# A change to a kernel

A Trainium2 kernel in raw Bass. Each change is traced through the code before it is run; then its result is given, and at the end why.

## The inputs

From the reference program:

~~~python
kernel_name = 'mk_gnn_preln_d4_gnn_r8_4fb028'
~~~

The reference program's inputs, by name, type and shape:

~~~text
x: float32 [6250, 256]
src: int32 [106250]
dst: int32 [106250]
edge_type_8: int32 [106250]
L0_gnn_W: float32 [256, 512]
L0_gnn_b: float32 [256]
L1_gnn_W_rel: float32 [8, 256, 256]
L1_gnn_W_root: float32 [256, 256]
L1_gnn_bias: float32 [256]
L1_gnn_ln_gamma: float32 [256]
L1_gnn_ln_beta: float32 [256]
L2_gnn_W: float32 [4, 256, 64]
L2_gnn_att: float32 [4, 128]
L3_gnn_W_pre: float32 [256, 256]
L3_gnn_b_pre: float32 [256]
L3_gnn_alpha_pre: float32 [256]
L3_gnn_W_mp: float32 [256, 256]
L3_gnn_b_mp: float32 [256]
L3_gnn_alpha_mp: float32 [256]
L3_gnn_W_post: float32 [256, 256]
L3_gnn_b_post: float32 [256]
~~~

## The kernel

This version passes the check below. Parts that the changes do not touch are left out, as marked.

~~~python
import concourse.bass as bass
from concourse import mybir
from contextlib import ExitStack
FP32 = mybir.dt.float32
BF16 = mybir.dt.bfloat16
I32 = mybir.dt.int32
ALU = mybir.AluOpType
ACT = mybir.ActivationFunctionType
AX = mybir.AxisListType
N, D, E = 6250, 256, 106250
R, H, F = 8, 4, 64
P = 128
NT = 50
NP = NT * P
RT = 49
# ... lines 16 to 34 left out
def wait(eng, sem, value):
    if isinstance(value, int) and value <= 0:
        return
    eng.wait_ge(sem, value)
class Chain:
    def __init__(self, eng, sem, base=0):
        self.eng, self.sem, self.base, self.n = eng, sem, base, 0
    def __call__(self, ins):
        self.n += 1
        ins.then_inc(self.sem, 1)
        self.eng.wait_ge(self.sem, self.base + self.n)
def build(nc, A, out):
    top = ExitStack()
    with top:
        def dram(name, shape, dt=FP32):
            return nc.dram_tensor(name, shape, dt).ap()
        dst_d = dram("dst_d", (CH, P))
        src_d = dram("src_d", (CH, P))
        rel_d = dram("rel_d", (CH, P))
        wgt_d = dram("wgt_d", (CH, P))
        item_gdst_d = dram("item_gdst_d", (ITEMS, P))
        item_ldst_d = dram("item_ldst_d", (ITEMS, P), BF16)
        link_d = dram("link_d", (ITEMS, P + 3))
        pack_d = dram("pack_d", (CH, P), I32)
        item_d = dram("item_d", (3, IG * P))
# ... lines 60 to 66 stand in the diff
        Hh = sb("Hh", [P, NT, D])
        ident = sb("ident", [P, P])
        iota = sb("iota", [P, P])
        item_dst = sb("item_dst", [P, IG * P])
        item_src = sb("item_src", [P, IG * P], I32)
        item_tile = sb("item_tile", [1, (RT + 1) * TS], I32)
        turn_tile = sb("turn_tile", [1, (RT + 3) * 4], I32)
        eps_c = sb("eps_c", [P, 1])
        one_c = sb("one_c", [P, 1])
        node = sb("node", [P, NT])
        last_dst = sb("last_dst", [P, NT], I32)
        stats = sb("stats", [P, NT, 6])
        rstd, nmr = sb("rstd", [P, NT]), sb("nmr", [P, NT])
        till_2 = top.enter_context(ExitStack())
        look_tile = sb("look_tile", [1, RT * LT], I32, ctx=till_2)
        ed_sb = sb("ed_sb", [P, NT * (H + 1)], ctx=till_2)
        till_1 = till_2.enter_context(ExitStack())
        item_rel = sb("item_rel", [P, IG * P], I32, ctx=till_1)
        item_wgt = sb("item_wgt", [P, IG * P], ctx=till_1)
        item_chunk = sb("item_chunk", [P, IG], I32, ctx=till_1)
        env = dict(locals())
        with Sums(env, "r0", D) as _:
            env["R0"] = env["sums"][:, :, :].rearrange("p t d -> p (t d)")
            last_edges(env)
        layer0(env)
        with Sums(env, "b1"):
            layer1_tables(env)
            layer1_sums(env)
# ... lines 95 to 104 stand in the diff
        self.nc, self.name, self.ctx, self.sems = nc, name, ExitStack(), []
    def __enter__(self):
        return self
    def __exit__(self, *a):
        self.ctx.close()
        self.nc.clear_and_free_semaphores(self.sems)
        self.nc.all_engine_barrier()
    def sb(self, name, shape, dt=FP32):
        return self.ctx.enter_context(self.nc.sbuf_tensor(f"{self.name}_{name}", shape, dt))
    def ps(self, name, shape, dt=FP32):
        return self.ctx.enter_context(self.nc.psum_tensor(f"{self.name}_{name}", shape, dt))
    def sem(self, name):
        self.sems.append(self.nc.alloc_semaphore(f"{self.name}_{name}"))
        return self.sems[-1]
def scan_view(d):
    return d.rearrange("c e -> (c e)").rearrange("(p f) -> p f", p=P)
KC = 30
GR = CH // KC + 1
NCOL = GR * KC
GB = 10
LB = 7
def last_edges(env):
    nc, A, X, Hh = env["nc"], env["A"], env["X"], env["Hh"]
    ident = env["ident"]
    banks = -(-GR // GB)
    with Phase(nc, "le") as ph:
        nlo, scale = ph.sb("nlo", [P, P], BF16), ph.sb("scale", [P, KC, 2], BF16)
# ... lines 132 to 135 left out
        ends = Hh[:, :, :].rearrange("p t d -> p (t d)")
        di, si = (ends[:, i * CH:(i + 1) * CH].bitcast(I32) for i in range(2))
        big, at = env["R0"][:, :], [0]
        def scratch(words):
            at[0] += words
            return big[:, at[0] - words:at[0]]
# ... lines 142 to 152 left out
        pt = [ph.ps(f"pt{i}", [P, 512]) for i in range(2)]
        pp = [ph.ps(f"pp{i}", [P, 512]) for i in range(banks)]
        ld, rd, unit, link, cst, cv, tr, dv, cols = (ph.sem(n) for n in (
            "ld", "padded", "identity", "pool_link", "const", "floats", "transposed", "dve", "columns"))
        el, fill, xl, packed, kept = (ph.sem(n) for n in ("ends_in", "filled", "x_in", "packed", "pack_stored"))
        eq, lo_s, hi_s, mm = (ph.sem(n) for n in ("equal", "lo_ready", "hi_ready", "sums"))
        ready, found, st, hn, put = (ph.sem(n) for n in ("chunks", "found", "stats", "rows_done", "put"))
        gat = [ph.sem(f"gathered{i}") for i in range(2)]
        sc = Scales(env, ph)
        batches = [(a, min(a + LB, RT)) for a in range(0, RT, LB)]
        CONST = 4 + KC
        with nc.Block() as block:
            @block.sync
            def _(sp):
                sp.wait_ge(rd, 1)
                full, rest = (LB - 1) * P, CH - 1 - (LB - 1) * P
                sp.dma_start(rw[:, 0:LB - 1, :], A["src"][0:full * P].rearrange("(g p f) -> p g f", p=P, f=P))\
                    .then_inc(ld, 16)
                sp.dma_start(rw[0:rest, LB - 1, :], A["src"][full * P:(CH - 1) * P].rearrange("(p f) -> p f", f=P))\
                    .then_inc(ld, 16)
                sp.dma_start(rw[rest:rest + 1, LB - 1, 0:E - (CH - 1) * P],
                             A["src"][(CH - 1) * P:E].rearrange("(a f) -> a f", a=1)).then_inc(ld, 16)
                sp.wait_ge(fill, 3)
                whole = FULLP * CH
                for t, name in ((di, "dst"), (si, "src")):
                    for a, b in EVEN:
                        sp.dma_start(t[a:b, :], A[name][a * CH:b * CH].rearrange("(p f) -> p f", f=CH)).then_inc(el, 16)
                    sp.dma_start(t[FULLP:FULLP + 1, 0:REST], A[name][whole:E].rearrange("(a f) -> a f", a=1))\
                        .then_inc(el, 16)
                for c in range(0, RT - 1, 12):
                    sp.dma_start(X[:, c:c + 12, :], A["x"][c * P:(c + 12) * P, :].rearrange("(t p) d -> p t d", p=P))\
                        .then_inc(xl, 16)
                sp.dma_start(X[0:LAST, RT - 1, :], A["x"][(RT - 1) * P:N, :]).then_inc(xl, 16)
                pack = env["pack_d"].rearrange("c e -> (c e)")
                sp.dma_start(pack[E:EP].rearrange("(a f) -> a f", a=1), X[P - 1:P, RT, 0:EP - E].bitcast(I32))\
# ... lines 188 to 193 left out
                for c in range(0, NT, 10):
                    sp.wait_ge(hn, c + 10)
                    sp.dma_start(env["h_d"][c * P:(c + 10) * P, :].rearrange("(t p) d -> p t d", p=P),
                                 Hh[:, c:c + 10, :]).then_inc(put, 16)
                sp.wait_ge(put, 80)
            @block.gpsimd
            def _(pool):
                chain = Chain(pool, link)
                chain(pool.memset(ident[:, :], 0.0))
                pool.affine_select(out=ident[:, :], in_=ident[:, :], compare_op=ALU.not_equal, fill=1.0,
                                   base=0, pattern=[[-1, P]], channel_multiplier=1).then_inc(unit, 1)
                pool.memset(X[:, RT - 1:NT, :], 0.0).then_inc(fill, 1)
                pool.memset(di, 0).then_inc(fill, 1)
                pool.memset(si, 0).then_inc(fill, 1)
                for k in range(KC):
                    pool.memset(scale[:, k, :], 2.0 ** (8 * (k + 1) - 127)).then_inc(cst, 1)
# ... lines 210 to 213 left out
                pool.memset(env["eps_c"][:, :], EPS).then_inc(cst, 1)
                pool.wait_ge(ready, 1)
# ... lines 216 to 223 left out
            def _(v):
                chain = Chain(v, dv)
                v.memset(rw[:, LB - 1, :], int(PADDST)).then_inc(rd, 1)
                v.wait_ge(ld, 48)
# ... lines 228 to 238 left out
                def one_hots(j):
# ... lines 240 to 242 left out
                    shape = [P, KC, NT // 2, 2]
                    v.tensor_tensor(hit[:, b, :, :].rearrange("p k (n e) -> p k n e", e=2),
                                    pairs(nlo[:, 0:NT]).unsqueeze(1).to_broadcast(shape),
                                    hi[:, s, :].unsqueeze(2).to_broadcast(shape), ALU.is_equal).then_inc(eq, 1)
                    full = [P, KC, P // 2, 2]
                    v.tensor_tensor(ohl[:, b, :, :].rearrange("p k (n e) -> p k n e", e=2),
                                    pairs(nlo[:, :]).unsqueeze(1).to_broadcast(full),
                                    lo[:, s, :].unsqueeze(2).to_broadcast(full), ALU.is_equal).then_inc(lo_s, 1)
                    v.wait_ge(eq, j + 1)
                    v.tensor_tensor(ohh[:, b, :, :].rearrange("p k (n e) -> p k n e", e=2),
                                    hit[:, b, :, :].rearrange("p k (n e) -> p k n e", e=2),
                                    scale[:, :, :].unsqueeze(2).to_broadcast(shape), ALU.mult).then_inc(hi_s, 1)
# ... lines 255 to 278 left out
                v.sem_inc(ready, 1)
                chain(v.tensor_scalar(none[:, :], T[:, :], 0.0, float(N), ALU.is_equal, ALU.mult))
                def find(n, a, b):
# ... lines 282 to 285 left out
                    v.sem_inc(found, 1)
# ... lines 287 to 294 left out
                for n, (a, b) in enumerate(batches):
                    for t in range(done, min(NT, done + (20 if n == 0 else 10))):
                        v.bn_stats(tile_of(env["stats"], t), tile_of(X, t)).then_inc(st, 1)
                        done = t + 1
                    if n == 4:
                        v.wait_ge(st, NT)
# ... lines 301 to 305 left out
            def _(act):
                act.wait_ge(cst, CONST + 1)
                sc.act(act)
                act.wait_ge(kept, 64)
                for t in range(NT):
                    normed(env, act, tile_of(Hh, t), t).then_inc(hn, 1)
            @block.tensor
            def _(pe):
                pe.wait_ge(unit, 1)
                pe.wait_ge(cv, 1)
                for g in range(LB):
                    last = pe.transpose(pt[g // 4][:, g % 4 * P:(g % 4 + 1) * P], rf[:, g, :], ident[:, :])
                    if g in (3, LB - 1):
                        last.then_inc(tr, 1)
                for j in range(GR):
                    b, c = j % 2, j % GB * NT
                    pe.wait_ge(lo_s, j + 1)
                    pe.wait_ge(hi_s, j + 1)
                    for k in range(KC):
                        last = pe.matmul(pp[j // GB][:, c:c + NT], ohl[:, b, k, :], ohh[:, b, k, :], start=(k == 0),
                                         stop=(k == KC - 1))
                    last.then_inc(mm, 1)
class Scales:
    def __init__(self, env, ph):
        self.env = env
        self.var, self.mean, self.dif, self.std = (ph.sb(n, [P, NT]) for n in ("var", "mean", "dif", "std"))
        self.summed, self.rooted, self.link, self.ready = (
            ph.sem(n) for n in ("var_ready", "root_ready", "scales_link", "scales_ready"))
    def dve(self, v):
        s, c = self.env["stats"], Chain(v, self.link)
        rstd, nmr = self.env["rstd"], self.env["nmr"]
        c(v.tensor_tensor(self.mean[:, :], s[:, :, 1], s[:, :, 4], ALU.add))
        c(v.tensor_tensor(self.dif[:, :], s[:, :, 1], s[:, :, 4], ALU.subtract))
        c(v.tensor_tensor(self.var[:, :], s[:, :, 2], s[:, :, 5], ALU.add))
        c(v.scalar_tensor_tensor(out=self.dif[:, :], in0=self.dif[:, :], scalar=0.25, in1=self.dif[:, :],
                                 op0=ALU.mult, op1=ALU.mult))
        v.scalar_tensor_tensor(out=self.var[:, :], in0=self.var[:, :], scalar=1.0 / D, in1=self.dif[:, :],
                               op0=ALU.mult, op1=ALU.add).then_inc(self.summed, 1)
        v.wait_ge(self.rooted, 1)
        c(v.reciprocal(rstd[:, :], self.std[:, :]))
        c(v.scalar_tensor_tensor(out=nmr[:, :], in0=self.mean[:, :], scalar=-0.5, in1=rstd[:, :],
                                 op0=ALU.mult, op1=ALU.mult))
        v.sem_inc(self.ready, 1)
    def act(self, act):
        act.wait_ge(self.summed, 1)
        act.activation(self.std[:, :], self.var[:, :], ACT.Sqrt, bias=self.env["eps_c"][:, 0:1])\
            .then_inc(self.rooted, 1)
        act.wait_ge(self.ready, 1)
def normed(env, act, out, t):
    return act.activation(out, tile_of(env["X"], t), ACT.Relu, bias=env["nmr"][:, bass.ds(t, 1)],
                          scale=env["rstd"][:, bass.ds(t, 1)])
def tile_of(a, t):
    return a[:, bass.ds(t, 1), :].rearrange("p a d -> p (a d)")
def flat(ap):
    return ap.rearrange("p k q -> p (k q)")
def load_rows(sp, sem, pairs):
    for t, a in pairs:
        sp.dma_start(t, a.rearrange("(a n) -> a n", a=1).partition_broadcast(P)).then_inc(sem, 16)
# ... lines 364 to 371 left out
class Dense:
    def __init__(self, env, name, width, kt=2, un=2):
        self.env, self.nc, self.kt, self.width, self.un = env, env["nc"], kt, width, un
        self.ph = ph = Phase(env["nc"], name)
        self.rows = ph.sb("rows", [P, 2, kt, P])
        self.rowsT = ph.sb("rowsT", [P, 2, kt, P])
        self.psT = [ph.ps(f"psT{i}", [P, kt, P]) for i in range(2)]
        self.psO = [ph.ps(f"psO{i}", [P, width]) for i in range(2)]
        self.rows_ready, self.transposed, self.copied, self.products, self.taken, self.mid_done, self.link = (
            ph.sem(n) for n in ("rows_ready", "transposed", "copied", "products", "taken", "mid_done", "link"))
    def turns(self, engine, step):
        un, n = self.un, NT // self.un
        def body(j, last=False):
# ... lines 385 to 390 left out
    def pe(self, pe, weights):
        ident = self.env["ident"]
        def transpose(a):
            pe.wait_ge(self.rows_ready, a.t + 1)
            wait(pe, self.copied, a.t - 1)
            for k in range(self.kt):
                last = pe.transpose(self.psT[a.u][:, k, :], self.rows[:, a.u, k, :], ident[:, :])
            last.then_inc(self.transposed, 1)
        def product(a):
# ... lines 400 to 432 left out
    def dve(self, v, pre, post, npre, npost, end=None, nend=0):
# ... lines 434 to 464 left out
GL = 5
def tile_stores(d, sp, parts):
    with sp.Fori(0, NT // 2) as j:
        for u in range(2):
            t = 2 * j + u
            sp.wait_ge(d.taken, t + 1)
            for slots, sems, target in parts:
                sp.dma_start(target(t), slots[:, u, :]).then_inc(sems[u], 16)
    for _, sems, _ in parts:
        for s in sems:
            sp.wait_ge(s, 16 * NT // 2)
def relation_weights(env):
    return env["Hh"][:, 0:2 * R, :].rearrange("p (k t) d -> p k (t d)", k=2)
def layer0(env):
    nc, A, X, Hh = env["nc"], env["A"], env["X"], env["Hh"]
    d = Dense(env, "l0", D, kt=4, un=2 * GL)
    with d.ph as ph:
        wn = ph.sb("wn", [P, 2, 4, P])
        wT = ph.sb("wT", [P, 4, D])
        bias = ph.sb("bias", [P, D])
# ... lines 485 to 488 left out
        ld, wt, wc, nr, go = (ph.sem(n) for n in ("loaded", "w_transposed", "w_copied", "ring", "go"))
        turn, next_w = ph.sem("turn"), ph.sem("next_weights")
        sc = Scales(env, ph)
        gs = [ph.sem(f"gathered{i}") for i in range(2 * GL)]
        with nc.Block() as block:
            @block.sync
            def _(sp):
                for a in range(2):
                    sp.dma_start(wn[:, a, :, :], A["L0_gnn_W"][a * P:(a + 1) * P, :].rearrange("p (k q) -> p k q", q=P))\
                        .then_inc(ld, 16)
                load_rows(sp, ld, [(bias[:, :], A["L0_gnn_b"])])
                sp.wait_ge(d.rows_ready, 2 * R)
                for r in range(R):
                    sp.dma_start(relation_weights(env)[:, :, r * D:(r + 1) * D],
                                 A["L1_gnn_W_rel"][r, :, :].rearrange("(k p) o -> p k o", p=P)).then_inc(next_w, 16)
                sp.wait_ge(next_w, 16 * R)
            @block.vector
            def _(v):
# ... lines 507 to 510 left out
                def pre(a, c):
# ... lines 512 to 515 left out
                def post(a, c):
                    t, u, h = a.t, a.u, a.h
                    c(v.tensor_tensor(res[:, u, :], d.psO[u][:, :], bias[:, :], ALU.add))
                    c(v.tensor_tensor(tile_of(X, t), tile_of(X, t), res[:, u, :], ALU.add))
                    v.sem_inc(turn, 1)
                    return v.bn_stats(tile_of(env["stats"], t), tile_of(X, t))
# ... lines 522 to 525 left out
            def _(pe):
                pe.wait_ge(ld, 48)
                for a in range(2):
                    wait(pe, wc, a)
                    for k in range(4):
                        last = pe.transpose(pw[:, k, :], wn[:, a, k, :], env["ident"][:, :])
                    last.then_inc(wt, 1)
                pe.wait_ge(wc, 2)
                d.pe(pe, lambda k: wT[:, k, :])
            @block.scalar
            def _(act):
                d.act(act)
                sc.act(act)
# ... lines 539 to 556 left out
def scan_parts(env, ph):
    words = env["sums"][:, :, :].rearrange("p t d -> p (t d)")
# ... lines 559 to 614 left out
def layer1_tables(env):
    nc, A = env["nc"], env["A"]
    q = R // 2
    ident, iota = env["ident"], env["iota"]
    with Phase(nc, "t1") as ph:
        words = env["Hh"][:, :, :].rearrange("p t d -> p (t d)")
# ... lines 621 to 625 left out
        rows, rowsT = ph.sb("rows", [P, 2, 2, P]), ph.sb("rowsT", [P, 2, 2, P])
        o = ph.sb("o", [P, 2, q * D])
        psT = [ph.ps(f"psT{i}", [P, 512]) for i in range(2)]
        psO = [ph.ps(f"psO{i}", [P, q * D]) for i in range(2)]
        pb = [ph.ps(f"pb{i}", [P, 512]) for i in range(2)]
        bias = ph.sb("bias", [P, D])
        ready, trn, cpy = ph.sem("rows_ready"), ph.sem("transposed"), ph.sem("copied")
# ... lines 633 to 635 left out
        st = [ph.sem(f"stored{i}") for i in range(2)]
# ... lines 637 to 659 left out
        near_d, links, put_k, fin, put_w, gat_w, lows, put_l, tr, cp = (ph.sem(n) for n in (
# ... lines 661 to 663 left out
        with nc.Block() as block:
# ... lines 665 to 747 left out
                pool.tensor_copy(env["sums"][:, :, :], bias[:, :].unsqueeze(1).to_broadcast([P, NT, D]))\
# ... lines 749 to 881 left out
            def _(pe):
                def transpose(t):
                    u = t % 2
                    pe.wait_ge(ready, t + 1)
                    wait(pe, cpy, t - 1)
                    for k in range(2):
                        last = pe.transpose(psT[u][:, k * P:(k + 1) * P], rows[:, u, k, :], ident[:, :])
                    last.then_inc(trn, 1)
                def product(t, s):
# ... lines 891 to 938 left out
            def _(act):
                def norm(t):
                    wait(act, trn, t - 1)
                    normed(env, act, flat(rows[:, t % 2, :, :]), t).then_inc(ready, 1)
                def copy(t):
                    act.wait_ge(trn, t + 1)
                    wait(act, mm[1], t - 1)
                    act.copy(flat(rowsT[:, t % 2, :, :]), psT[t % 2][:, 0:2 * P]).then_inc(cpy, 1)
                def half(t, s):
# ... lines 948 to 962 left out
WZ = H * (F + 1)
# ... lines 964 to 967 left out
NA = 4
# ... lines 969 to 985 left out
def attention(env):
    nc, sums = env["nc"], env["sums"]
    W = 3 * H
    with Phase(nc, "at") as ph:
# ... lines 990 to 1002 left out
        fd, fe, one = ph.sb("fd", [1, H]), ph.sb("fe", [1, H]), ph.sb("one", [1, P])
        noh, fac = ph.sb("noh", [P, 1]), ph.sb("fac", [P, H])
        tmp = ph.sb("tmp", [P, NA, P])
# ... lines 1006 to 1008 left out
        ps = [ph.ps(f"ps{i}", [P, 512]) for i in range(NA)]
# ... lines 1010 to 1015 left out
        const, past, go, staged, cols, link, selected, looked, scored, turned, ev_in = (ph.sem(n) for n in (
# ... lines 1017 to 1021 left out
        shifted, exps, turned_back, factors_out, apart, built, scaled, products, added = (ph.sem(n) for n in (
# ... lines 1023 to 1028 left out
        with nc.Block() as block:
            @block.gpsimd
            def _(pool):
                pool.iota(pidx[:, :], pattern=[[0, 1]], base=0, channel_multiplier=1,
                          allow_small_or_imprecise_dtypes=True).then_inc(const, 1)
                pool.wait_ge(const, CONST)
                def step(g, b, n):
                    pool.wait_ge(staged, g + 1)
                    pool.sem_inc(go, 1)
                    for m in range(U // Q):
                        wait(pool, scaled, U // Q * (g - 2) + m + 1)
                        pool.sem_inc(go, 1)
                        for k in range(m * Q, (m + 1) * Q):
                            pool.indirect_dma_start(out=G[:, b, k, :], out_offset=None, in_=env["z_t"][:, :],
                                                    in_offset=bass.IndirectOffsetOnAxis(ap=r_idx[:, b, k:k + 1], axis=0))\
                                .then_inc(gs[b], 16)
                groups(pool, step)
            @block.sync
            def _(sp):
                flat_dst = env["item_ldst_d"].rearrange("c e -> (c e)").rearrange("(a n) -> a n", a=1)
                def load(g, b):
                    sp.dma_start(drow[:, b, :], flat_dst[:, bass.ds(g * U * P, U * P)].partition_broadcast(P))\
                        .then_inc(rl[b], 16)
                    for h in range(H):
                        sp.dma_start(lk[h * U:(h + 1) * U, b, :], env["link_d"][bass.ds(g * U, U), :]).then_inc(rl[b], 16)
                def step(g, b, n):
                    if more(g, 2):
                        sp.wait_ge(shifted, g + 1)
                        load(g + 2, b)
                load(0, 0)
                load(1, 1)
                groups(sp, step)
            @block.scalar
            def _(act):
# ... lines 1063 to 1068 left out
                def distance(i, k, b):
                    wait(act, built, i - NA + 1)
                    act.activation(tmp[:, slot(k, b), :], env["iota"][:, :], ACT.Abs, bias=r_dst[:, b, k:k + 1],
                                   scale=-1.0).then_inc(apart, 1)
                def select(i, k, b):
                    act.wait_ge(apart, i + 1)
                    wait(act, products, i - NW + 1)
                    act.activation(S[:, k % NW, :], tmp[:, slot(k, b), :], ACT.Relu, bias=env["one_c"][:, 0:1],
                                   scale=-1.0).then_inc(built, 1)
# ... lines 1078 to 1115 left out
            def _(v):
# ... lines 1117 to 1135 left out
                def scale(i, k, b):
# ... lines 1137 to 1241 left out
            def _(pe):
                ident = env["ident"]
# ... lines 1244 to 1255 left out
                def turn(g):
                    pe.wait_ge(scored, g + 1)
                    wait(pe, factors_out, g)
                    pe.sem_inc(past, 1)
                    pe.transpose(turned_e, flat(e[:, :, :]), ident[:, :]).then_inc(turned, 1)
# ... lines 1261 to 1316 left out
class Sums:
    def __init__(self, env, name, width=D):
        self.env, self.name, self.width, self.ctx = env, name, width, ExitStack()
    def __enter__(self):
        self.env["sums"] = self.ctx.enter_context(
            self.env["nc"].sbuf_tensor(f"{self.name}_sums", [P, NT, self.width], FP32))
        return self
    def __exit__(self, *a):
        self.ctx.close()
NS = 6
NB = 3
# ... lines 1328 to 1331 left out
class Turns:
    def __init__(self, env, ph, table, idx, weighted, G=None):
        self.env, self.nc, self.table, self.idx, self.weighted = env, env["nc"], table, idx, weighted
# ... lines 1335 to 1338 left out
        self.ps = [ph.ps(f"ps{i}", [P, D]) for i in range(NS)]
        self.staged, self.go, self.built, self.products, self.added = (
            ph.sem(n) for n in ("staged", "go", "selections", "products", "added"))
# ... lines 1342 to 1383 left out
        to = tile_of(self.env["sums"], tile)
        v.tensor_tensor(to, to, self.ps[k % NS][:, :], ALU.add).then_inc(self.added, 1)
    def product(self, pe, g, k):
# ... lines 1387 to 1392 left out
def layer1_sums(env):
    nc, A, X, sums = env["nc"], env["A"], env["X"], env["sums"]
    W = D + 2 * H
    with Phase(nc, "a1") as ph:
        m = Turns(env, ph, env["rel_t"], env["item_rel"], True, env["Hh"][:, 0:U, :])
        w1, w2 = ph.sb("w1", [P, 2, D]), ph.sb("w2", [P, 2, W])
        att, pr = ph.sb("att", [P, H, 2 * F]), ph.sb("pr", [P, 2, D])
        gam, bet = ph.sb("gam", [P, D]), ph.sb("bet", [P, D])
        h, rowsT = ph.sb("h", [P, NB, D]), ph.sb("rowsT", [P, 2, P])
# ... lines 1402 to 1404 left out
        h2, rowsT2 = ph.sb("h2", [P, D]), ph.sb("rowsT2", [P, 2, P])
        o = ph.sb("o", [P, NB, WR])
        psT, psO = ph.ps("psT", [P, 512]), ph.ps("psO", [P, 512])
        ld, wr, ones, link, turn = (ph.sem(n) for n in ("loaded", "weights", "ones", "link", "turn"))
# ... lines 1409 to 1411 left out
        normed2, turned2, copied2, product2, out = (ph.sem(n) for n in (
            "next_normed", "next_turned", "next_copied", "next_products", "z_ready"))
        st = [ph.sem(f"stored{i}") for i in range(NB)]
        heads = lambda ap, n=F: ap.rearrange("p (h f) -> p h f", f=n)
        with nc.Block() as block:
            @block.gpsimd
            def _(pool):
                m.groups(pool, lambda g, n: m.gather(pool, g, n))
# ... lines 1420 to 1437 left out
            def _(act):
                def root_rows(g, n, t):
                    wait(act, updated, g - NB + 1)
                    act.activation(h[:, n, :], tile_of(X, t), ACT.Relu, bias=env["nmr"][:, bass.ds(t, 1)],
                                   scale=env["rstd"][:, bass.ds(t, 1)]).then_inc(normed1, 1)
                def root_copy(g):
                    act.wait_ge(turned1, g + 1)
                    wait(act, root, g)
                    act.copy(flat(rowsT[:, :, :]), psT[:, 0:D]).then_inc(copied1, 1)
# ... lines 1447 to 1449 left out
                def deviations(g):
                    act.wait_ge(var1, g + 1)
                    act.activation(mv1[:, 3:4], mv1[:, 1:2], ACT.Sqrt, bias=env["eps_c"][:, 0:1]).then_inc(root1, 1)
                    act.wait_ge(var2, g + 1)
                    act.activation(mv2[:, 4:5], mv2[:, 1:2], ACT.Sqrt, bias=env["eps_c"][:, 0:1]).then_inc(root2, 1)
                def next_rows(g, t):
                    act.wait_ge(updated, g + 1)
                    wait(act, turned2, g)
                    act.activation(h2[:, :], tile_of(X, t), ACT.Relu, bias=mv2[:, 3:4], scale=mv2[:, 2:3])\
                        .then_inc(normed2, 1)
                    act.wait_ge(turned2, g + 1)
                    wait(act, product2, g)
                    act.copy(flat(rowsT2[:, :, :]), psT[:, 0:D]).then_inc(copied2, 1)
                def z_rows(g, n, t, later):
                    act.wait_ge(product2, g + 1)
                    wait(act, st[n], 16 * later)
                    act.copy(heads(o[:, n, 0:WZ], F + 1)[:, :, 0:F], heads(psO[:, 0:D]))
                    act.copy(env["ed_sb"][:, bass.ds(t * (H + 1), H)], psO[:, D + H:W])
                    act.copy(o[:, n, WZ:WR], psO[:, D:D + H]).then_inc(out, 1)
# ... lines 1469 to 1501 left out
            def _(v):
                CN = 8
                def conv_rows(g, t):
                    v.wait_ge(root, g + 1)
                    v.wait_ge(added, U * (g + 1))
                    v.tensor_tensor(cv[:, :], tile_of(sums, t), psO[:, 0:D], ALU.add).then_inc(conv, 1)
                def hidden(g, n):
# ... lines 1509 to 1511 left out
                    v.sem_inc(turn, 1)
                    c(v.bn_stats(st1[:, :], y[:, :]))
                    v.sem_inc(turn, 1)
                    v.bn_aggr(mv1[:, 0:2], st1[:, :]).then_inc(var1, 1)
                def update(g, t):
# ... lines 1517 to 1526 left out
                    v.sem_inc(turn, 1)
                    c(v.bn_stats(st2[:, :], x))
                    v.sem_inc(turn, 1)
                    v.bn_aggr(mv2[:, 0:2], st2[:, :]).then_inc(var2, 1)
                def next_scales(g):
# ... lines 1532 to 1534 left out
                    v.scalar_tensor_tensor(out=mv2[:, 3:4], in0=mv2[:, 0:1], scalar=-1.0, in1=mv2[:, 2:3],
                                           op0=ALU.mult, op1=ALU.mult).then_inc(updated, 1)
                    assert c.n == CN - 7
                added = m.added
# ... lines 1539 to 1556 left out
                v.wait_ge(ld, 128)
# ... lines 1558 to 1573 left out
            def _(pe):
                ident = env["ident"]
                def transpose(rows, ps, sem):
                    for k in range(2):
                        last = pe.transpose(ps[:, k * P:(k + 1) * P], rows[:, k * P:(k + 1) * P], ident[:, :])
                    last.then_inc(sem, 1)
# ... lines 1580 to 1589 left out
                def turn_next(g, last):
                    pe.wait_ge(normed2, g + 1)
                    pe.wait_ge(copied1, last + 1)
                    wait(pe, copied2, g)
                    transpose(h2, psT, turned2)
                def next_product(g):
                    pe.wait_ge(copied2, g + 1)
# ... lines 1597 to 1599 left out
                    last.then_inc(product2, 1)
# ... lines 1601 to 1612 left out
                pe.wait_ge(ld, 128)
# ... lines 1614 to 1618 left out
def layer3_sums(env):
    nc, A, X, Hh, sums = env["nc"], env["A"], env["X"], env["Hh"], env["sums"]
    with Phase(nc, "a3") as ph:
        m = Turns(env, ph, env["m_t"], env["item_src"], False)
        w, b, one = ph.sb("w", [P, 2, D]), ph.sb("b", [1, D]), ph.sb("one", [1, P])
        alpha, r, h2 = ph.sb("alpha", [P, D]), ph.sb("r", [P, D]), ph.sb("h2", [P, D])
        rowsT, o = ph.sb("rowsT", [P, 2, P]), ph.sb("o", [P, NB, D])
        psT, psO = ph.ps("psT", [P, 512]), ph.ps("psO", [P, 512])
        ld, ones, link = ph.sem("loaded"), ph.sem("ones"), ph.sem("link")
        rows, turned, copied, product, out = (ph.sem(n) for n in (
            "rows_ready", "rows_turned", "rows_copied", "products_out", "out_ready"))
        st, tail = [ph.sem(f"stored{i}") for i in range(NB)], [ph.sem(f"stored_last{i}") for i in range(NB)]
        with nc.Block() as block:
            @block.gpsimd
            def _(pool):
                m.groups(pool, lambda g, n: m.gather(pool, g, n))
            @block.sync
            def _(sp):
                sp.dma_start(w[:, :, :], A["L3_gnn_W_post"].rearrange("(k p) o -> p k o", p=P)).then_inc(ld, 16)
                load_rows(sp, ld, [(alpha[:, :], A["L3_gnn_alpha_mp"])])
                sp.dma_start(b[:, :], A["L3_gnn_b_post"].rearrange("(a n) -> a n", a=1)).then_inc(ld, 16)
                def step(g, n):
                    low = sp.value_load(env["turn_tile"][0:1, bass.ds(4 * g + 4 + 3, 1)], min_val=0, max_val=RT - 2)
                    t = sp.value_load(env["turn_tile"][0:1, bass.ds(4 * g + 2, 1)], min_val=0, max_val=RT - 1)
                    sp.wait_ge(out, g + 1)
                    sp.dma_start(env["out"][bass.ds(low * P, P), :], o[:, n, :], cond=t < RT - 1).then_inc(st[n], 16)
# ... lines 1645 to 1647 left out
                for n in range(NB):
                    sp.wait_ge(st[n], 16 * len(range(n, RT, NB)))
                    sp.wait_ge(tail[n], 16 * len(range(n, RT, NB)))
            @block.scalar
            def _(act):
                def copy(g):
                    act.wait_ge(turned, g + 1)
                    wait(act, product, g)
                    act.copy(flat(rowsT[:, :, :]), psT[:, 0:D]).then_inc(copied, 1)
                def step(g, n):
                    m.stage(act, g + 2, (n + 2) % NB)
                    if not (isinstance(g, int) and g == 0):
                        copy(g - 1)
                for g in range(2):
                    m.stage(act, g, g)
                step(0, 0)
                with act.Fori(0, (RT - 4) // NB) as j:
                    for n in range(NB):
                        step(NB * j + n + 1, (n + 1) % NB)
                for g in range(RT - 3, RT):
                    step(g, g % NB)
                copy(RT - 1)
            @block.vector
            def _(v):
                def rows_in(g, t):
                    c = Chain(v, link, 2 * g)
                    v.wait_ge(m.added, U * (g + 1))
                    wait(v, turned, g)
                    c(prelu(v, c, r[:, :], tile_of(sums, t), alpha[:, :], r[:, :]))
                    v.tensor_tensor(h2[:, :], tile_of(Hh, t), r[:, :], ALU.add).then_inc(rows, 1)
                def rows_out(g, n, t, later):
                    v.wait_ge(product, g + 1)
                    wait(v, st[n], 16 * later)
                    wait(v, tail[n], 16 * later)
                    v.scalar_tensor_tensor(out=o[:, n, :], in0=psO[:, 0:D], scalar=0.0, in1=tile_of(X, t),
# ... lines 1683 to 1695 left out
                v.memset(one[:, :], 1.0).then_inc(ones, 1)
                v.wait_ge(ld, 48)
                for g in range(4):
                    step(g, g % NB, 0)
                with v.Fori(0, (RT - 4) // NB) as j:
# ... lines 1701 to 1708 left out
            def _(pe):
                def turn(g):
                    pe.wait_ge(rows, g + 1)
                    wait(pe, copied, g)
                    for k in range(2):
                        last = pe.transpose(psT[:, k * P:(k + 1) * P], h2[:, k * P:(k + 1) * P], env["ident"][:, :])
                    last.then_inc(turned, 1)
                def last_product(g):
                    pe.wait_ge(copied, g + 1)
                    wait(pe, out, g)
                    pe.matmul(psO[:, 0:D], one[:, :], b[:, :], start=True, stop=False)
                    for k in range(2):
                        last = pe.matmul(psO[:, 0:D], rowsT[:, k, :], w[:, k, :], start=False, stop=(k == 1))
                    last.then_inc(product, 1)
                def step(g, n):
                    late = not (isinstance(g, int) and g == 0)
                    for k in range(U):
                        m.product(pe, g, k)
                        if late and k == 8:
                            turn(g - 1)
                        if late and k == 11:
                            last_product(g - 1)
                pe.wait_ge(ld, 48)
                pe.wait_ge(ones, 1)
# ... lines 1733 to 1830 stand in the diff
def kernel(**inputs):
    import numpy as _np
    import concourse.bacc as _bacc
    from concourse import mybir as _mybir
    from concourse.bass_utils import run_bass_kernel_spmd as _run
    nc = _bacc.Bacc("TRN2", target_bir_lowering=False, num_devices=1)
    arrays, args = {}, {}
    for name in _INS:
        a = _np.ascontiguousarray(inputs[name])
        arrays[f"in_{name}"] = a
        args[name] = nc.dram_tensor(f"in_{name}", a.shape, _mybir.dt.from_np(a.dtype), kind="ExternalInput").ap()
    out = nc.dram_tensor("out_x", (N, D), _mybir.dt.float32, kind="ExternalOutput").ap()
    build(nc, args, out)
    r = _run(nc, [arrays], core_ids=[0])
    return r.results[0]["out_x"]
~~~

## The check

Each version is built for the chip and then run in the instruction-level simulator with its race detector on. The run must end, and the outputs must be finite and agree with the reference within bounds. A version can fail by a data race, a semaphore race, a deadlock, NaN or inf, wrong values, a read of memory that it has not written, or a refusal by the build. The simulator fills memory that was never written with NaN and refuses most reads of bytes that still belong to an earlier tile. The race detector takes semaphore waits and drains, with what follows from them, as order. Queue order serves between TensorE's matmuls and transposes, except in the row-tile case below; on another engine it does not order a compute instruction's write after an earlier compute instruction's read, whatever the distance. It also counts as data races, when nothing orders them, two engines on one PSUM bank and 32-partition quadrant, reads included; two matmuls from different row tiles of one tiling mode into one bank and quadrant; and two Pool instructions in which different Q7 cores both read or both write the same 16 partitions, the cores being counted from each operand's start partition. A wait on an engine's compute instruction covers its earlier compute instructions. Most reads of SBUF or PSUM bytes last written under another tensor's name are refused, padding included.

## Change 1, to the kernel above

~~~diff
--- before.py
+++ after.py
@@ -60,7 +60,7 @@
         h_d = dram("h_d", (NP, D))
         rel_t = dram("rel_t", (RT * P * R, D))
         z_t = dram("z_t", (RT * P, H * (F + 1) + H))
-        m_t = dram("m_t", (NP, D))
+        m_t = dram("m_t", (RT * P, D))
         def sb(name, shape, dt=FP32, ctx=top):
             return ctx.enter_context(nc.sbuf_tensor(name, shape, dt))
         X = sb("X", [P, NT, D])
@@ -95,10 +95,9 @@
         till_1.close()
         with Sums(env, "b2", WZ):
             attention(env)
-            add_attention(env)
-        till_2.close()
-        with Sums(env, "b3"):
             layer3_tables(env)
+            env["sums"] = env["sums"][:, :, :].rearrange("p t d -> p (t d)")[:, 0:NT * D].rearrange(
+                "p (t d) -> p t d", d=D)
             layer3_sums(env)
 class Phase:
     def __init__(self, nc, name):
@@ -1733,98 +1732,186 @@
                 m.groups(pe, step)
                 turn(RT - 1)
                 last_product(RT - 1)
-def add_attention(env):
-    nc, X = env["nc"], env["X"]
-    with Phase(nc, "aa") as ph:
-        den, rec, o = ph.sb("den", [P, GL, H]), ph.sb("rec", [P, GL, H]), ph.sb("o", [P, GL, D])
-        link, turn, fin = ph.sem("link"), ph.sem("turn"), ph.sem("stats_in")
-        sc = Scales(env, ph)
-        with nc.Block() as block:
-            @block.vector
-            def _(v):
-                with v.Fori(0, NT // GL) as n:
-                    gh = env["sums"][:, bass.ds(GL * n, GL), :].rearrange("p t (h f) -> p t h f", h=H)
-                    c = Chain(v, link, 8 * n)
-                    c(v.tensor_scalar(den[:, :, :], gh[:, :, :, F], 0.0, None, ALU.is_le))
-                    c(v.tensor_tensor(den[:, :, :], den[:, :, :], gh[:, :, :, F], ALU.add))
-                    c(v.reciprocal(rec[:, :, :], den[:, :, :]))
-                    for h in range(H):
-                        v.tensor_tensor(o[:, :, h * F:(h + 1) * F], gh[:, :, h, 0:F],
-                                        rec[:, :, h:h + 1].to_broadcast([P, GL, F]), ALU.mult).then_inc(link, 1)
-                    v.wait_ge(link, 8 * n + 7)
-                    xg = X[:, bass.ds(GL * n, GL), :]
-                    v.tensor_tensor(xg, xg, o[:, :, :], ALU.add).then_inc(link, 1)
-                    v.wait_ge(link, 8 * n + 8)
-                    v.sem_inc(turn, 1)
-                    for k in range(GL):
-                        v.bn_stats(tile_of(env["stats"], GL * n + k), tile_of(X, GL * n + k)).then_inc(fin, 1)
-                v.wait_ge(fin, NT)
-                sc.dve(v)
-            @block.scalar
-            def _(act):
-                sc.act(act)
 def prelu(v, c, out, x, alpha, tmp):
     c(v.scalar_tensor_tensor(out=tmp, in0=x, scalar=0.0, in1=alpha, op0=ALU.min, op1=ALU.mult))
     return v.scalar_tensor_tensor(out=out, in0=x, scalar=0.0, in1=tmp, op0=ALU.max, op1=ALU.add)
+TB = 7
+NORM, TURN, OUT1, SHAPED, TURN2, OUT2 = TB, TB, TB + 1, TB + 2, TB + 3, TB + 4
 def layer3_tables(env):
-    nc, A, X, Hh = env["nc"], env["A"], env["X"], env["Hh"]
-    d = Dense(env, "p3", D)
-    with d.ph as ph:
-        w = ph.sb("w", [P, 2, D])
-        bias, alpha = ph.sb("bias", [P, D]), ph.sb("alpha", [P, D])
-        x, tmp = ph.sb("x", [P, 2, D]), ph.sb("tmp", [P, 2, D])
-        ld = ph.sem("loaded")
-        with nc.Block() as block:
-            @block.sync
-            def _(sp):
-                sp.dma_start(w[:, :, :], A["L3_gnn_W_pre"].rearrange("(k p) o -> p k o", p=P)).then_inc(ld, 16)
-                load_rows(sp, ld, [(bias[:, :], A["L3_gnn_b_pre"]), (alpha[:, :], A["L3_gnn_alpha_pre"])])
-            @block.vector
-            def _(v):
-                v.wait_ge(ld, 48)
-                def post(a, c):
-                    t, u, h = a.t, a.u, a.h
-                    c(v.tensor_tensor(x[:, u, :], d.psO[u][:, :], bias[:, :], ALU.add))
-                    return prelu(v, c, tile_of(Hh, t), x[:, u, :], alpha[:, :], tmp[:, u, :])
-                d.dve(v, None, post, 0, 2)
-            @block.tensor
-            def _(pe):
-                pe.wait_ge(ld, 48)
-                d.pe(pe, lambda k: w[:, k, :])
-            @block.scalar
-            def _(act):
-                d.act(act, pre=lambda a: normed(env, act, flat(d.rows[:, a.u, :, :]), a.t))
-    d = Dense(env, "m3", D)
-    with d.ph as ph:
-        w = ph.sb("w", [P, 2, D])
-        bias, o = ph.sb("bias", [P, D]), ph.sb("o", [P, 2, D])
-        ld, clear = ph.sem("loaded"), ph.sem("sums_cleared")
-        st = [ph.sem(f"stored{i}") for i in range(2)]
+    nc, A, X, Hh, sums = env["nc"], env["A"], env["X"], env["Hh"], env["sums"]
+    words = sums[:, :, :].rearrange("p t d -> p (t d)")
+    half = D // 2
+    with Phase(nc, "t3") as ph:
+        w1, w2 = ph.sb("w1", [P, 2, D]), ph.sb("w2", [P, 2, D])
+        b1, b2, one = ph.sb("b1", [1, D]), ph.sb("b2", [1, D]), ph.sb("one", [1, P])
+        alpha, tmp = ph.sb("alpha", [P, D]), ph.sb("tmp", [P, 2, D])
+        den, rec = ph.sb("den", [P, TB, H]), ph.sb("rec", [P, RT, H])
+        ot = ph.sb("ot", [P, 3, D])
+        var, mean, dif, std = (ph.sb(n, [P, NT]) for n in ("var", "mean", "dif", "std"))
+        rows, rowsT, rowsT2 = ph.sb("rows", [P, 2, D]), ph.sb("rowsT", [P, 2, 2, P]), ph.sb("rowsT2", [P, 2, 2, P])
+        o = ph.sb("o", [P, 3, D])
+        psT, psA, psU, psM = ([ph.ps(f"{n}{i}", [P, 512]) for i in range(2)] for n in ("psT", "psA", "psU", "psM"))
+        ld, const, link, weight, heads, added, st, clear = (ph.sem(n) for n in (
+            "loaded", "const", "link", "weights_ready", "heads_ready", "added", "stats", "cleared"))
+        summed, rooted, scaled = (ph.sem(n) for n in ("var_ready", "std_ready", "scales_ready"))
+        normed3, turned, copied, product, shaped = (ph.sem(n) for n in (
+            "rows_normed", "rows_turned", "rows_copied", "products", "h_ready"))
+        turned2, copied2, product2, ready = (ph.sem(n) for n in ("h_turned", "h_copied", "m_products", "m_ready"))
+        stored = [ph.sem(f"stored{i}") for i in range(3)]
         with nc.Block() as block:
             @block.gpsimd
             def _(pool):
-                pool.memset(env["sums"][:, :, :], 0.0).then_inc(clear, 1)
-                pool.wait_ge(clear, 1)
+                for n in range(RT // TB):
+                    a, b = n * TB * WZ, min((n + 1) * TB * WZ, NT * D)
+                    pool.wait_ge(added, TB * (n + 1))
+                    pool.memset(words[:, a:b], 0.0).then_inc(clear, 1)
+                pool.memset(words[:, RT * WZ:NT * D], 0.0).then_inc(clear, 1)
+                pool.wait_ge(clear, RT // TB + 1)
             @block.sync
             def _(sp):
-                sp.dma_start(w[:, :, :], A["L3_gnn_W_mp"].rearrange("(k p) o -> p k o", p=P)).then_inc(ld, 16)
-                load_rows(sp, ld, [(bias[:, :], A["L3_gnn_b_mp"])])
-                tile_stores(d, sp, [(o, st, lambda t: env["m_t"][bass.ds(t * P, P), :])])
+                for t, name in ((w1, "L3_gnn_W_pre"), (w2, "L3_gnn_W_mp")):
+                    sp.dma_start(t[:, :, :], A[name].rearrange("(k p) o -> p k o", p=P)).then_inc(ld, 16)
+                for t, name in ((b1, "L3_gnn_b_pre"), (b2, "L3_gnn_b_mp")):
+                    sp.dma_start(t[:, :], A[name].rearrange("(a n) -> a n", a=1)).then_inc(ld, 16)
+                load_rows(sp, ld, [(alpha[:, :], A["L3_gnn_alpha_pre"])])
+                for t in range(RT):
+                    sp.wait_ge(ready, t + 1)
+                    sp.dma_start(env["m_t"][t * P:(t + 1) * P, :], o[:, t % 3, :]).then_inc(stored[t % 3], 16)
+                for i in range(3):
+                    sp.wait_ge(stored[i], 16 * len(range(i, RT, 3)))
             @block.vector
             def _(v):
-                v.wait_ge(ld, 32)
-                def post(a, c):
-                    t, u, h = a.t, a.u, a.h
-                    wait(v, st[u], 16 * h)
-                    return v.tensor_tensor(o[:, u, :], d.psO[u][:, :], bias[:, :], ALU.add)
-                d.dve(v, None, post, 0, 0)
+                c = Chain(v, link)
+                def weights(n):
+                    d = sums[:, n * TB:(n + 1) * TB, :].rearrange("p t (h f) -> p t h f", h=H)[:, :, :, F]
+                    c(v.tensor_scalar(den[:, :, :], d, 0.0, None, ALU.is_le))
+                    c(v.tensor_tensor(den[:, :, :], den[:, :, :], d, ALU.add))
+                    v.reciprocal(rec[:, n * TB:(n + 1) * TB, :], den[:, :, :]).then_inc(weight, 1)
+                    v.wait_ge(weight, n + 1)
+                def add_rows(t):
+                    x = tile_of(X, t)
+                    s = tile_of(sums, t).rearrange("p (h f) -> p h f", h=H)
+                    c(v.tensor_tensor(ot[:, t % 3, half:D].rearrange("p (h f) -> p h f", f=F), s[:, H // 2:H, 0:F],
+                                      rec[:, t, H // 2:H].unsqueeze(2).to_broadcast([P, H // 2, F]), ALU.mult))
+                    v.wait_ge(heads, t + 1)
+                    v.tensor_tensor(x, x, ot[:, t % 3, :], ALU.add).then_inc(added, 1)
+                    v.wait_ge(added, t + 1)
+                    v.bn_stats(tile_of(env["stats"], t), x).then_inc(st, 1)
+                def variance(n):
+                    v.wait_ge(st, TB * (n + 1))
+                    r = slice(n * TB, (n + 1) * TB)
+                    s = env["stats"][:, r, :]
+                    c(v.tensor_tensor(mean[:, r], s[:, :, 1], s[:, :, 4], ALU.add))
+                    c(v.tensor_tensor(dif[:, r], s[:, :, 1], s[:, :, 4], ALU.subtract))
+                    c(v.tensor_tensor(var[:, r], s[:, :, 2], s[:, :, 5], ALU.add))
+                    c(v.scalar_tensor_tensor(out=dif[:, r], in0=dif[:, r], scalar=0.25, in1=dif[:, r],
+                                             op0=ALU.mult, op1=ALU.mult))
+                    v.scalar_tensor_tensor(out=var[:, r], in0=var[:, r], scalar=1.0 / D, in1=dif[:, r],
+                                           op0=ALU.mult, op1=ALU.add).then_inc(summed, 1)
+                def scales(n):
+                    r = slice(n * TB, (n + 1) * TB)
+                    v.wait_ge(rooted, n + 1)
+                    c(v.reciprocal(env["rstd"][:, r], std[:, r]))
+                    v.scalar_tensor_tensor(out=env["nmr"][:, r], in0=mean[:, r], scalar=-0.5, in1=env["rstd"][:, r],
+                                           op0=ALU.mult, op1=ALU.mult).then_inc(scaled, 1)
+                def shape(t):
+                    v.wait_ge(product, t + 1)
+                    prelu(v, c, tile_of(Hh, t), psA[t % 2][:, 0:D], alpha[:, :], tmp[:, t % 2, :]).then_inc(shaped, 1)
+                v.memset(one[:, :], 1.0).then_inc(const, 1)
+                v.wait_ge(ld, 80)
+                for s in range(RT + SHAPED):
+                    if s < RT:
+                        if s % TB == 0:
+                            weights(s // TB)
+                        add_rows(s)
+                        if s % TB == TB - 1:
+                            variance(s // TB)
+                    if SHAPED <= s:
+                        shape(s - SHAPED)
+                    if s < RT and s % TB == TB - 1:
+                        scales(s // TB)
+            @block.scalar
+            def _(act):
+                def head_rows(t):
+                    act.wait_ge(weight, t // TB + 1)
+                    wait(act, added, t - 2)
+                    for h in range(H // 2):
+                        last = act.activation(ot[:, t % 3, h * F:(h + 1) * F], sums[:, t, h * (F + 1):h * (F + 1) + F],
+                                              ACT.Copy, scale=rec[:, t, h:h + 1])
+                    last.then_inc(heads, 1)
+                def roots(n):
+                    r = slice(n * TB, (n + 1) * TB)
+                    act.wait_ge(summed, n + 1)
+                    act.activation(std[:, r], var[:, r], ACT.Sqrt, bias=env["eps_c"][:, 0:1]).then_inc(rooted, 1)
+                def norm(t):
+                    act.wait_ge(scaled, t // TB + 1)
+                    wait(act, turned, t - 1)
+                    normed(env, act, rows[:, t % 2, :], t).then_inc(normed3, 1)
+                def copy(t):
+                    act.wait_ge(turned, t + 1)
+                    wait(act, product, t - 1)
+                    act.copy(flat(rowsT[:, t % 2, :, :]), psT[t % 2][:, 0:D]).then_inc(copied, 1)
+                def copy2(t):
+                    act.wait_ge(turned2, t + 1)
+                    wait(act, product2, t - 1)
+                    act.copy(flat(rowsT2[:, t % 2, :, :]), psU[t % 2][:, 0:D]).then_inc(copied2, 1)
+                def m_rows(t):
+                    act.wait_ge(product2, t + 1)
+                    wait(act, stored[t % 3], 16 * (t // 3))
+                    act.copy(o[:, t % 3, :], psM[t % 2][:, 0:D]).then_inc(ready, 1)
+                for s in range(RT + OUT2 + 1):
+                    if s < RT:
+                        head_rows(s)
+                    if 0 <= s - OUT2 - 1 < RT:
+                        m_rows(s - OUT2 - 1)
+                    if 0 <= s - OUT2 < RT:
+                        copy2(s - OUT2)
+                    if 0 <= s - OUT1 < RT:
+                        copy(s - OUT1)
+                    if s % TB == TB - 1 and s < RT:
+                        roots(s // TB)
+                    if 0 <= s - NORM < RT:
+                        norm(s - NORM)
             @block.tensor
             def _(pe):
-                pe.wait_ge(ld, 32)
-                d.pe(pe, lambda k: w[:, k, :])
-            @block.scalar
-            def _(act):
-                d.act(act, pre=lambda a: act.copy(flat(d.rows[:, a.u, :, :]), tile_of(Hh, a.t)))
+                ident = env["ident"]
+                def turn(t):
+                    pe.wait_ge(normed3, t + 1)
+                    wait(pe, copied, t - 1)
+                    for k in range(2):
+                        last = pe.transpose(psT[t % 2][:, k * P:(k + 1) * P], rows[:, t % 2, k * P:(k + 1) * P], ident[:, :])
+                    last.then_inc(turned, 1)
+                def first_product(t):
+                    pe.wait_ge(copied, t + 1)
+                    wait(pe, shaped, t - 1)
+                    pe.matmul(psA[t % 2][:, 0:D], one[:, :], b1[:, :], start=True, stop=False)
+                    for k in range(2):
+                        last = pe.matmul(psA[t % 2][:, 0:D], rowsT[:, t % 2, k, :], w1[:, k, :], start=False, stop=(k == 1))
+                    last.then_inc(product, 1)
+                def turn_h(t):
+                    pe.wait_ge(shaped, t + 1)
+                    wait(pe, copied2, t - 1)
+                    for k in range(2):
+                        last = pe.transpose(psU[t % 2][:, k * P:(k + 1) * P], Hh[:, t, k * P:(k + 1) * P], ident[:, :])
+                    last.then_inc(turned2, 1)
+                def second_product(t):
+                    pe.wait_ge(copied2, t + 1)
+                    wait(pe, ready, t - 1)
+                    pe.matmul(psM[t % 2][:, 0:D], one[:, :], b2[:, :], start=True, stop=False)
+                    for k in range(2):
+                        last = pe.matmul(psM[t % 2][:, 0:D], rowsT2[:, t % 2, k, :], w2[:, k, :], start=False, stop=(k == 1))
+                    last.then_inc(product2, 1)
+                pe.wait_ge(ld, 80)
+                pe.wait_ge(const, 1)
+                for s in range(TURN, RT + OUT2):
+                    if 0 <= s - TURN < RT:
+                        turn(s - TURN)
+                    if 0 <= s - OUT1 < RT:
+                        first_product(s - OUT1)
+                    if 0 <= s - TURN2 < RT:
+                        turn_h(s - TURN2)
+                    if 0 <= s - OUT2 < RT:
+                        second_product(s - OUT2)
 _INS = ['x', 'src', 'dst', 'edge_type_8', 'L0_gnn_W', 'L0_gnn_b', 'L1_gnn_W_rel', 'L1_gnn_W_root', 'L1_gnn_bias',
         'L1_gnn_ln_gamma', 'L1_gnn_ln_beta', 'L2_gnn_W', 'L2_gnn_att', 'L3_gnn_W_pre', 'L3_gnn_b_pre',
         'L3_gnn_alpha_pre', 'L3_gnn_W_mp', 'L3_gnn_b_mp', 'L3_gnn_alpha_mp', 'L3_gnn_W_post', 'L3_gnn_b_post']
~~~

### Trace

1. The diff, hunk by hunk.
   - `m_t` shrinks from NP = 6400 rows to RT*P = 6272.
   - In `build`, `add_attention`, `till_2.close()` and `Sums(env, "b3")` go. `layer3_tables` now runs inside `Sums(env, "b2", WZ)`, and `env["sums"]` is then rebound to a [P, 50, 256] view of its first 12800 words.
   - `add_attention` and the two `Dense` phases are replaced by one `t3` phase. It holds the new buffers w1..o, PSUM psT, psA, psU and psM (two each), the semaphores loaded..stored, and streams for Pool, SP, DVE, ACT and PE with stage offsets 7, 7, 8, 9, 10, 11.

2. Could `m_t` be gathered beyond 6272 rows, or be left partly unwritten? SP stores `env["m_t"][t * P:(t + 1) * P, :]` for t = 0..48, so all 6272 rows are written. It finally waits `stored[i]` for 17, 16 and 16 stores. N is 6250, and the sibling table `z_t` also has RT*P rows. The construction of `item_src` is left out.

3. Space. All PSUM tensors are [P, 512] fp32, one bank each, and 4*2 = 8 banks fill PSUM exactly; the neighbouring phases release theirs. In SBUF, X 51200, Hh 51200 and b2 sums 52000 make 154400 bytes. The t3 buffers total about 24 KB: w1 and w2 4096, ot and o 3072 each, rows, rowsT, rowsT2 and tmp 2048 each, with small ones beside them. The a3 phase now carries 800 more bytes of sums, 1000 of `ed_sb`, and `look_tile`. IG, TS, LT and the Turns buffers are left out, so the total cannot be formed; attention already ran with these same long-lived tensors.

4. The clear and its readers. Does Pool erase words still in use? Trip n = 0 clears words 0..1820 after `added` >= 7; n = 3 clears 5460..7280 after 28; n = 6 clears 10920..12740 after 49. With WZ = 260 these are exactly tiles 7n..7n+6. `added` comes from the DVE add, which follows the chained head multiply and `v.wait_ge(heads, t + 1)`, so the ACT reads are finished too. `weights(n)` was earlier on DVE and was waited. The last memset takes 12740..12800, in tile 49, which nobody in t3 reads. The a3 view uses 0..12800, all zeroed under the same name b2_sums. Closed by `added`.

5. Views. `tile_of` on the rebound AP slices with `bass.ds` and merges, as `Hh[:, 0:U, :]` and `env["R0"][:, :]` are APs handled likewise. `sums` inside `layer3_tables` is taken before the rebinding, with width 260, so `(h f)` splits into 4*65 and index F = 64 is the denominator.

6. `rec`, `den` and `ot`. `den` is rewritten by `weights(n+1)` after `weight` >= n+1 covers the reciprocal. `rec` ranges are disjoint. ACT writes the first half of `ot[:, t % 3]` after `wait(act, added, t - 2)`: at t = 3 it needs added >= 1, so tile 0 was consumed. At t = 48 it needs 46, tile 45. The DVE half follows its own `v.wait_ge(added, t + 1)` for earlier tiles. The halves 0..128 and 128..256 match h = 0, 1 and h = 2, 3. The two Copy activations take `rec[:, t, h:h+1]` as scale; the Trainium skill allows a [128,1] pointer scale, and the Copy signature in use has no bias operand. Only the second increments `heads`, and a wait on it covers the first.

7. Statistics. `bn_stats` follows `added` >= t+1; `variance(n)` follows `st` >= 7(n+1), and its ranges of mean, dif and var are disjoint by n. 49 = 7*7 leaves no remainder. ACT `roots(n)` waits `summed`, DVE `scales(n)` waits `rooted`, and `norm` waits `scaled`. X of tile t was written by an earlier DVE instruction that `scaled` covers. Tile 49's scales are no longer computed; printed a3 lines read X and Hh, not `rstd`.

8. Double buffers.
   - `rows[t%2]`: `wait(act, turned, t - 1)` means tile t-2 is turned.
   - `psT`: `copied` >= t-1. `rowsT`: `product` >= t-1. `psA`: `shaped` >= t-1.
   - `psU`: `copied2`. `rowsT2`: `product2`. `psM`: `ready`. All use t-1.
   - `o[t%3]`: `stored[t % 3]` >= 16*(t//3). At t = 3 that is 16, so two stores on one semaphore are never both in flight.
   - DVE `tmp[t%2]` has no direct wait on its own earlier read. Shape t+2 waits `product` >= t+3, and that product's PE step waited `shaped` >= t+1. The chain orders it.
   PE and the reader of a bank therefore never overlap in it, which is what the Trainium skill's bank-collision rule requires.

9. Do the streams deadlock? At s = 6 DVE does tile 6, variance(0), then scales(0), which waits for ACT roots(0) at s = 6. ACT at s = 6 has only head_rows(6), needing added >= 4, ahead of it. At s = 7 norm(0) needs scaled 1, present. At s = 13 DVE runs add_rows(13), variance(1), shape(4), scales(1). shape(4) needs product(4), which is PE step 12, needing ACT copy(4) at step 12, needing PE turn(4) at step 11, needing ACT norm(4) at step 11 and scaled 1. ACT step 13's roots(1) waits the variance issued before shape. At step 14 norm(7) needs scaled 2 from DVE step 13. In general ACT step s needs PE step s-1 for both copies and m_rows; PE step s needs ACT step s and DVE step s-1; DVE's shape needs PE step s-1. The direction is acyclic.

10. Ends. DVE runs s up to 57, so shape(48) is issued. PE runs to 59, so second_product(48) is issued. ACT runs to 60, so m_rows(48) is issued. SP then stores tile 48. `ld` has exactly five DMAs: two weights, two biases, alpha, giving 80; no intermediate count is waited on.

11. Matmuls and values. Each group starts with `one` x bias, start=True, K = 1, then two K = 128 products in the same bank; TensorE order serves and no other group shares the bank. `one` is guarded by `const`. The prelu takes one PSUM input with SBUF alpha or tmp, so the single-PSUM-input limit holds. Bias before prelu, zero-denominator replacement, layer norm and second product keep the old arithmetic. Hh[:, t] is written by `shape` before `turn_h` reads it under `shaped`, and a3 only uses t < RT.

12. Weighing. No order, count or shape fault was found. The riskiest new access is Pool's memset over sums while ACT and DVE work on later tiles; `pool.wait_ge(added, TB * (n + 1))` together with DVE's wait on `heads` closes it. What remains open is the unseen SBUF total in a3. The forecast is a pass.

Verdict before the run: it passes the check (chance of passing: 85 in 100).

### Result

The version passed the check.

## Why change 1 passed

A near version deadlocked:

~~~text
DeadlockException: Deadlock detected!
simulate(): machine quiescent with 18 timeline(s) still parked — deadlock:
  core 0 I-13939: parked on SemWait { wait: SyncWait { sync_type: semaphore, id: 105, ant_name: Some("t3_added"), wait_mode: sem_ge_imm, wait_value: Some(14), wait_reg: None }, receive_overhead_ns: 35 }
  core 0 I-13960: parked on SemWait { wait: SyncWait { sync_type: semaphore, id: 119, ant_name: Some("t3_m_ready"), wait_mode: sem_ge_imm, wait_value: Some(1), wait_reg: None }, receive_overhead_ns: 0 }
[cut]
~~~

From that version to this one:

~~~diff
--- before.py
+++ after.py
@@ -1863,8 +1863,8 @@
                     if s < RT:
                         head_rows(s)
+                    if 0 <= s - OUT2 - 1 < RT:
+                        m_rows(s - OUT2 - 1)
                     if 0 <= s - OUT2 < RT:
-                        m_rows(s - OUT2)
-                    if 0 <= s - TURN2 < RT:
-                        copy2(s - TURN2)
+                        copy2(s - OUT2)
                     if 0 <= s - OUT1 < RT:
                         copy(s - OUT1)
~~~

The riskiest part is the stage order on ACT against the order on PE. In the passing code ACT reaches `copy2(s - OUT2)` at step t+11 for tile t, while PE issues `turn_h(t)` at its step t+10. So `copy2(0)` at ACT step 11 needs only PE step 10, and that step needs `norm(3)` and `copy(2)`, both issued on ACT at step 10. `m_rows(s - OUT2 - 1)` likewise trails `second_product` by one step.

The near version had `copy2(s - TURN2)`. At ACT step 10, `copy2(0)` waits `turned2` >= 1. PE issues `turn_h(0)` at its step 10, after `turn(3)`, which waits `normed3` >= 4. `norm(3)` stands behind `copy2(0)` on ACT, so the two queues wait on each other.

The message fits. ACT stops before `m_rows(0)`, so `t3_m_ready` never reaches 1 (I-13960, likely SP's first store). `head_rows` ends at tile 10, so `added` stops at 11, short of the 14 awaited by I-13939, likely Pool's second clear. The ACT and PE waits themselves are in the cut part. The deciding rule is in-order issue on each engine plus the code's semaphore waits; it comes from the code, and the message confirms the stall.

On a chip. No chip run of this version is shown, and a pass in the simulator leaves that open.

The trace in hindsight. The forecast was right. Step 9 decided it: "ACT step s needs PE step s-1 for both copies and m_rows" recounts correctly, with `copy` at t+8 against `turn` at t+7, `copy2` at t+11 against t+10, and `m_rows` at t+12 against `second_product` at t+11. That one-step lag is what the near version lacked for both `copy2` and `m_rows`; its queues stop at `copy2(0)`, one ACT step before `m_rows(0)`. Step 12 named the Pool memset as the riskiest access, and the ACT stage lag was the tighter margin. 

Step 3 left the a3 space total open, and step 2 left the construction of `item_src` unseen; the pass settles both for this check.

To carry over. When per-tile stages are software-pipelined across in-order queues, check for every wait whether its producer stands behind a wait on work the consumer's own queue issues later in the same step. Here one step of lag of `copy2` behind `turn_h`, and of `m_rows` behind `second_product`, keeps the queues free of a cycle; with `copy2` alone moved, `m_rows(0)` at ACT step 11 would wait for a product that needs work issued behind it.
